# A change to a kernel

A Trainium2 kernel in raw Bass. Each change is traced through the code before it is run; then its result is given, and at the end why.

## The inputs

From the reference program:

~~~python
kernel_name = 'mk_rec_standalone_d1_rec_r8_6c65bb'
~~~

The reference program's inputs, by name, type and shape:

~~~text
r_dense_x: float32 [512, 13]
r_cat_idx: int32 [512, 26]
L0_rec_emb_table: float32 [26, 12500, 128]
L0_rec_Wd1: float32 [13, 512]
L0_rec_bd1: float32 [512]
L0_rec_Wd2: float32 [512, 256]
L0_rec_bd2: float32 [256]
L0_rec_Wdf: float32 [256, 128]
L0_rec_bdf: float32 [128]
L0_rec_Wt1: float32 [479, 1024]
L0_rec_bt1: float32 [1024]
L0_rec_Wt2: float32 [1024, 1024]
L0_rec_bt2: float32 [1024]
L0_rec_Wt3: float32 [1024, 512]
L0_rec_bt3: float32 [512]
L0_rec_Wt4: float32 [512, 256]
L0_rec_bt4: float32 [256]
L0_rec_Wo: float32 [256, 1]
L0_rec_bo: float32 [1]
~~~

## The kernel

This version passes the check below. Parts that the changes do not touch are left out, as marked.

~~~python
import concourse.bass as bass
from concourse import mybir
from contextlib import ExitStack
F32 = mybir.dt.float32
F32R = mybir.dt.float32r
I32 = mybir.dt.int32
U32 = mybir.dt.uint32
ALU = mybir.AluOpType
ACT = mybir.ActivationFunctionType
P = 128
N_CAT, N_CONT, E, VOCAB = 26, 13, 128, 12500
BATCH = 512
TILES = BATCH // P
BOT = [N_CONT, 512, 256, E]
NZ = N_CAT + 1
HALF = NZ // 2
PAIRS = NZ * HALF
PAIR_CHUNKS = 3
IC = NZ // PAIR_CHUNKS
PC = IC * HALF
TOP = [PAIRS + E, 1024, 1024, 512, 256]
M1, M2, M3 = (n // P for n in TOP[1:4])
HALF2 = TOP[2] // 2
Q = 4
GROUPS = P // Q
SQ = 32
SETS = 4
SET = P // SETS
BF = P // SET
SET_BLOCKS = 6
BLOCKS = N_CAT
SET_COLUMNS = TILES * SETS * SET_BLOCKS
GROUP_BLOCKS = [4, 3, 4, 2, 4, 3, 4, 1, 1]
NG = len(GROUP_BLOCKS)
GROUP_FROM = [sum(GROUP_BLOCKS[:g]) for g in range(NG)]
ACT_ZT, DVE_ZT = 8, 7
ACT_GROUPS = (0, 2, 4, 6)
RING = 34
PRODUCTS_1, PRODUCTS_2, PRODUCTS_3 = 6 * PAIR_CHUNKS, 6 * M1, 3 * M2
FEATURES_1 = [{6: [0]}] * 3 + [{}]
FEATURES_2 = [{3: [1], 18: [2], 28: [3], 46: [4]}] * 3 + [{}]
FEATURES_3 = [{1: [5], 7: [6], 9: [7], 12: [8]}] * 3 + [{}]
GRAMS_2 = [{10: 0, 34: 1}] * 3 + [{}]
GRAMS_3 = [{5: 2, 14: 3}] * 3 + [{}]
TURN_3_IN_1, LAYER_4_IN_1 = 3, 6
SUMS = 5
FIRST_CHUNKS = 2
FIRST_PAIRS = PRODUCTS_3 - 3
ACT_ROWS = IC
FIRST_COLUMNS = 2 * SET_BLOCKS
TURN_1, TURN_1B = PRODUCTS_1 - 5, 4
TURN_2 = PRODUCTS_2 // 2 + 6
TURN_2B = 4
TURNS = 5
LAST_TURN = 7
LOADS = [("w2", 0), ("w2", 1), ("w2", 2), ("w1", 0), ("w1", 1), ("w1", 2)] + [("w2", k) for k in range(3, M1)] + [("w3", k) for k in range(0, M2, 2)]
LOADS_12 = PAIR_CHUNKS + M1
IN_FLIGHT = 3
WHOLE_SPLITS = LOADS_12 - 1
SPLITS = [(name, k, 0, TOP[1]) for name, k in LOADS[:WHOLE_SPLITS]]
SPLITS += [("w2", M1 - 1, h * 512, 512) for h in range(2)]
SPLITS += [("w3", k, 0, 512) for k in range(M2)]
SPLITS_1 = 1 + SPLITS.index(("w1", 2, 0, TOP[1]))
SPLITS_H0, SPLITS_H1 = WHOLE_SPLITS + 4, WHOLE_SPLITS + 8
def split_of_w2(k):
    return max(n for n, s in enumerate(SPLITS) if s[0:2] == ("w2", k))
COLS = {}
_at = 0
# ... lines 69 to 71 left out
N_SMALL = _at
ROW2, ROW3, ROW4, ROWO = 0, TOP[2], TOP[2] + TOP[3], TOP[2] + TOP[3] + TOP[4]
N_ROWS = ROWO + TOP[4]
ROW1 = N_ROWS
def block_column(t, i):
    u, i = divmod(BLOCKS * t + i, BLOCKS // 2)
    if i == SET_BLOCKS:
        return SET_COLUMNS + u
    return 2 * SET_BLOCKS * u + (i if i < SET_BLOCKS else i - 1)
def group_of(i):
    return max(g for g in range(NG) if GROUP_FROM[g] <= i)
def at_least(engine, sem, n):
    if n > 0:
        engine.wait_ge(sem, n)
def build(nc, x_t, cat_idx, emb, small, rows_in, wd1, wd2, wdf, wt1, wt2, wt3, wt4, out):
    ctx = ExitStack()
    with ctx:
        def sb(name, shape, dt=F32, where=ctx):
            return where.enter_context(nc.sbuf_tensor(name, shape, dt))
        def pb(name, shape, dt=F32):
            return ctx.enter_context(nc.psum_tensor(name, shape, dt))
        def sem(name):
            return ctx.enter_context(nc.semaphore(name))
# ... lines 95 to 106 left out
        bc = sb("bc", [P, N_ROWS])
# ... lines 108 to 111 left out
        raw = sb("raw", [P, 2, HALF2])
# ... lines 113 to 116 left out
        ident = sb("ident", [P, P])
        row_of = sb("row_of", [P, TILES * BLOCKS], I32)
        a3 = sb("a3", [P, M3, P])
# ... lines 120 to 136 left out
            quarter = sb("quarter", [P, 1], where=start)
# ... lines 138 to 145 left out
        tp = pb("tp", [P, 2, 512])
        gp = pb("gp", [P, 4, 512])
        mp = pb("mp", [P, 2, 512])
# ... lines 149 to 183 left out
        l2_ready = sem("l2_ready")
        a2_hi = sem("a2_hi")
        a2_lo = sem("a2_lo")
        l3_ready = sem("l3_ready")
        raw_ready = sem("raw_ready")
        turned = sem("turned")
        a3_ready = sem("a3_ready")
        a4_act = sem("a4_act")
        a4_dve = sem("a4_dve")
        l4_ready = sem("l4_ready")
        z4_ready = sem("z4_ready")
        logits_ready = sem("logits_ready")
        logits_turned = sem("logits_turned")
        probs_ready = sem("probs_ready")
        out_done = sem("out_done")
        def bias(name, m):
            return sm[:, COLS[name] + m:COLS[name] + m + 1]
        def sums_of(t, i):
            return mp[:, (SUMS * t + i) % 2, :]
        def last_turned(k0, k1):
            return tp[:, 1, 0:P] if k0 == 2 else tp[:, 0, (k0 % 3) * P:(k0 % 3 + k1 - k0) * P]
        def pairs_by_chunk(c0, c1):
            return gp[0:PC, 1 + c0:1 + c1, 0:P]
        def grams_by_column(i0, i1):
            return gp[:, 0:2, :].rearrange("p k (g j) -> p j (k g)", j=SQ)[:, i0:i1, :]
        def pairs_of(i0, n):
            flat = xb[:].rearrange("p a b -> p (a b)")
            return bass.AP(tensor=flat.tensor, offset=flat.offset + (SQ + 1) * i0 + SQ, ap=[list(flat.ap[0]), [SQ + 1, n], [SQ, HALF]])
        def zt_features(j, f0, f1):
            return zt[:].rearrange("p g q f -> p (g q) f")[:, SET * (j % 2):SET * (j % 2 + 1), f0:f1]
        def transposed(g, n0, nf):
            return gp[:, 2 + g % 2, n0 * SET:(n0 + nf) * SET].rearrange("p (f r) -> p r f", f=nf)
        def split_weights(n):
            name, k, c, size = SPLITS[n]
            if name == "w1":
                return [w[0:PC, k, :] for w in (w1, w1l)]
            if name == "w2":
                return [w[:, k, c:c + size] for w in (w2, w2l)]
            return [w[:, k, :] for w in (w3, w3l)]
        def split_bank(n):
            if n >= WHOLE_SPLITS:
                return mp[:, 0 if SPLITS_H0 <= n < SPLITS_H1 else 1, :]
            rows_of = PC if SPLITS[n][0] == "w1" else P
            return tp[:].rearrange("p k n -> p (k n)")[0:rows_of, :]
        block = ctx.enter_context(nc.Block())
        @block.sync
        def _(sp):
            sp.dma_start(idx[:], cat_idx).then_inc(idx_in, 16)
            sp.dma_start(wd1_sb[:], wd1).then_inc(bottom_in, 16)
            sp.dma_start(xc[:], x_t).then_inc(bottom_in, 16)
            sp.dma_start(sm[:], small).then_inc(small_in, 16)
# ... lines 235 to 237 left out
            def load_to_split(n):
                name, k = LOADS[n]
                if name == "w1":
                    dst, src = w1[0:PC, k, :], wt1[k * PC:(k + 1) * PC, :]
                elif name == "w2":
                    dst, src = w2[:, k, :], wt2[k * P:(k + 1) * P, :]
                else:
                    dst, src = w3[:, k:k + 2, :].rearrange("p k n -> p (k n)"), wt3[:, k // 2, :]
                sp.dma_start(dst, src).then_inc(w_in[n], 16)
            load_to_split(0)
            sp.dma_start(w1d[:], wt1[PAIRS:PAIRS + E, :]).then_inc(w1d_in, 16)
            load_to_split(1)
            sp.dma_start(bt1[:], bass.AP(tensor=rows_in.tensor, offset=rows_in.offset + ROW1, ap=[[0, P], [1, TOP[1]]])).then_inc(bt1_in, 16)
            for n in range(2, LOADS_12):
                if n >= IN_FLIGHT:
# ... lines 253 to 257 left out
            sp.wait_ge(w_in[LOADS_12], 16)
            sp.dma_start(bc[:], bass.AP(tensor=rows_in.tensor, offset=rows_in.offset, ap=[[0, P], [1, N_ROWS]])).then_inc(rows_sem, 16)
            for n in range(LOADS_12 + 2, len(LOADS)):
                sp.wait_ge(w_in[n - 1], 16)
# ... lines 262 to 272 left out
        def _(pool):
            pool.iota(step[:], pattern=[[0, SETS * TILES], [VOCAB, SET_BLOCKS]], base=0, channel_multiplier=0).then_inc(step_made, 1)
            pool.memset(ident[:], 0.0).then_inc(ident_made, 1)
            pool.wait_ge(ident_made, 1)
            pool.affine_select(out=ident[:], in_=ident[:], compare_op=ALU.not_equal, fill=1.0, base=0,
# ... lines 278 to 293 left out
        def _(pe):
            def bottom():
                pe.wait_ge(bottom_in, 32)
                n = 0
                for m in range(4):
                    at_least(pe, bot_out, n - 1)
                    pe.matmul(mp[:, n % 2, :], wd1_sb[:, m * P:(m + 1) * P], xc[:], start=True, stop=True).then_inc(bot_ready, 1)
                    n += 1
                pe.wait_ge(wd2_in, 32)
                for m in range(2):
                    at_least(pe, bot_out, n - 1)
                    for k in range(4):
                        if m == 0:
                            pe.wait_ge(bot_out, k + 1)
                        last = pe.matmul(mp[:, n % 2, :], wd2_sb[:, k, m * P:(m + 1) * P], h1[:, k, :], start=(k == 0), stop=(k == 3))
                    last.then_inc(bot_ready, 1)
                    n += 1
                for k in range(2):
                    pe.wait_ge(bot_out, 4 + k + 1)
                    last = pe.matmul(mp[:, n % 2, :], wdf_sb[:, k, :], h2[:, k, :], start=(k == 0), stop=(k == 1))
                last.then_inc(bot_ready, 1)
            def dense_products(n):
                t, h = divmod(n, 2)
                if n == 0:
                    pe.wait_ge(bot_out, 7)
                elif n >= 2:
                    pe.wait_ge(pre_out, n - 1)
                pe.matmul(mp[:, (n + 1) % 2, :], dense_t[:, t * P:(t + 1) * P], w1d[:, h * 512:(h + 1) * 512], start=True, stop=True).then_inc(pre_ready, 1)
            def transpose_features(t, g):
                i0, nb = GROUP_FROM[g], GROUP_BLOCKS[g]
                pe.wait_ge(gathered[t % 2][g], 16 * nb * (t // 2 + 1))
                if g == 2:
                    pe.wait_ge(zt_act, ACT_ZT * t + 1)
                elif g == 3:
                    pe.wait_ge(zt_dve, DVE_ZT * t + 2)
                elif g == 4:
                    pe.wait_ge(zt_act, ACT_ZT * t + 3)
                elif g == 5:
                    pe.wait_ge(zt_dve, DVE_ZT * t + 3)
                elif g == 6:
                    pe.wait_ge(zt_act, ACT_ZT * t + 5)
                elif g == 7:
                    pe.wait_ge(zt_dve, DVE_ZT * t + 5)
                elif g == 8:
                    pe.wait_ge(zt_act, ACT_ZT * t + 7)
                for n in range(nb):
                    last = pe.transpose(gp[:, 2 + g % 2, n * P:(n + 1) * P], rows[:, (BLOCKS * t + i0 + n) % RING, :], ident[:])
                last.then_inc(ft_ready, 1)
            def grams(t, j):
                pe.wait_ge(zt_act, ACT_ZT * t + 2 * (j + 1))
                pe.wait_ge(zt_dve, DVE_ZT * t + (1, 3, 4, 7)[j])
                for g in range(GROUPS // SETS * j, GROUPS // SETS * (j + 1)):
                    for q in range(Q):
                        c = SQ * (g % 16)
                        last = pe.matmul(gp[SQ * q:SQ * (q + 1), g // 16, c:c + NZ], zt[:, g % 16, q, :], zt[:, g % 16, q, 0:NZ], start=True, stop=True)
                last.then_inc(gram_ready, 1)
            def transpose_pairs(t, chunks):
                for c in chunks:
                    if c == 0:
                        pe.wait_ge(xp_act, t + 1)
                        pe.wait_ge(xb_ready, 2 * (t + 1))
                    if c > 0:
                        pe.wait_ge(xp_dve, 2 * t + c)
                    src = xp[:, IC * c:IC * (c + 1), :].rearrange("p i d -> p (i d)")
                    pe.transpose(pairs_by_chunk(c, c + 1)[:, 0, :], src, ident[:]).then_inc(pairs_ready, 1)
            def layer_1(t):
                for n in range(PRODUCTS_1):
                    if n == 2 * PAIR_CHUNKS:
                        pe.wait_ge(xt_lo, t + 1)
                    for g in FEATURES_1[t].get(n, ()):
                        transpose_features(t + 1, g)
                    if n == 0:
                        if t == 0:
                            pe.wait_ge(w_lo, SPLITS_1)
                            pe.wait_ge(pre_out, 2 * TILES)
                        pe.wait_ge(xt_hi, PAIR_CHUNKS * t + 1)
                    if n in (2, 4):
                        pe.wait_ge(xt_hi, PAIR_CHUNKS * t + n // 2 + 1)
                    if n == TURN_3_IN_1 and t > 0:
                        turn(t - 1, 4)
                    if n == LAYER_4_IN_1 and t > 0:
                        layer_4(t - 1)
                    if n == TURN_1:
                        if t == 0:
                            pe.wait_ge(w_lo, WHOLE_SPLITS)
                        turn(t, 0)
                    h, r = divmod(n, PRODUCTS_1 // 2)
                    c, part = (r // 2, r % 2) if r < 2 * PAIR_CHUNKS else (r - 2 * PAIR_CHUNKS, 2)
                    a, w = ((xth, w1h), (xth, w1l), (xtl, w1h))[part]
                    last = pe.matmul(sums_of(t, h), a[0:PC, c, :], w[0:PC, c, h * 512:(h + 1) * 512], start=(r == 0), stop=(r == PRODUCTS_1 // 2 - 1))
                    if r == PRODUCTS_1 // 2 - 1:
                        last.then_inc(l1_ready, 1)
            def turn(t, i):
                pe.wait_ge(raw_ready, TURNS * t + i + 1)
                for c in range(4):
                    last = pe.transpose(tp[:, i % 2, c * P:(c + 1) * P], raw[:, i % 2, c * P:(c + 1) * P], ident[:])
                last.then_inc(turned, 1)
            def layer_2(t):
                for n in range(PRODUCTS_2):
                    for g in FEATURES_2[t].get(n, ()):
                        transpose_features(t + 1, g)
                    if n in GRAMS_2[t]:
                        grams(t + 1, GRAMS_2[t][n])
                    if n == TURN_1B:
                        turn(t, 1)
                    if n == TURN_2:
                        turn(t, 2)
                    h, k, part = n // (3 * M1), n % (3 * M1) // 3, n % 3
                    if t == 0 and h == 0 and part == 0:
                        pe.wait_ge(w_lo, 1 + split_of_w2(k))
                    if t == 0 and n == PRODUCTS_2 // 2:
                        pe.wait_ge(w_lo, SPLITS_H0)
                    cols = slice(h * HALF2, (h + 1) * HALF2)
                    if h == 0 and k % 4 == 0 and part == 0:
                        pe.wait_ge(a1_hi, 2 * t + k // 4 + 1)
                    if h == 0 and k % 4 == 0 and part == 2:
                        pe.wait_ge(a1_lo, 2 * t + k // 4 + 1)
                    a, w = ((a1h, w2h), (a1h, w2l), (a1l, w2h))[part]
                    last = pe.matmul(sums_of(t, 2 + h), a[:, k, :], w[:, k, cols], start=(k == 0 and part == 0), stop=(k == M1 - 1 and part == 2))
                    if k == M1 - 1 and part == 2:
                        last.then_inc(l2_ready, 1)
            def layer_3(t):
                if t == 0:
                    pe.wait_ge(w_lo, SPLITS_H1)
                for n in range(PRODUCTS_3):
                    if t == 0 and n == 3 * SPLITS[SPLITS_H1][1]:
                        pe.wait_ge(w_lo, len(SPLITS))
                    for g in FEATURES_3[t].get(n, ()):
                        transpose_features(t + 1, g)
                    if n in GRAMS_3[t]:
                        grams(t + 1, GRAMS_3[t][n])
                    if n == TURN_2B:
                        turn(t, 3)
                    if n == FIRST_PAIRS:
                        transpose_pairs(t + 1, range(FIRST_CHUNKS))
                    k, part = n // 3, n % 3
                    if k % 4 == 0 and part == 0:
                        pe.wait_ge(a2_hi, 2 * t + k // 4 + 1)
                    if k % 4 == 0 and part == 2:
                        pe.wait_ge(a2_lo, 2 * t + k // 4 + 1)
                    a, w = ((a2h, w3h), (a2h, w3l), (a2l, w3h))[part]
                    last = pe.matmul(sums_of(t, 4), a[:, k, :], w[:, k, :], start=(n == 0), stop=(n == PRODUCTS_3 - 1))
                last.then_inc(l3_ready, 1)
            def last_layer_3(t):
                for half in range(2):
                    for h in range(2):
                        for n in range(PRODUCTS_3 // 2):
                            if half == 0 and h == 1 and n == 0:
                                turn(t, 3)
                            if half == 1 and h == 1 and n == LAST_TURN:
                                last_turn(t, 0)
                                last_turn(t, 1)
                            k, part = 4 * half + n // 3, n % 3
                            if h == 0 and n == 0:
                                pe.wait_ge(a2_hi, 2 * t + half + 1)
                            if h == 0 and n == 2:
                                pe.wait_ge(a2_lo, 2 * t + half + 1)
                            a, w = ((a2h, w3h), (a2h, w3l), (a2l, w3h))[part]
                            last = pe.matmul(gp[:, 2 + h, 0:TOP[3] // 2], a[:, k, :], w[:, k, h * 2 * P:(h + 1) * 2 * P],
                                             start=(half == 0 and n == 0), stop=(half == 1 and n == PRODUCTS_3 // 2 - 1))
                        if half == 1:
                            last.then_inc(l3_ready, 1)
            def last_turn(t, k):
                pe.wait_ge(raw_ready, TURNS * t + 4 + (1 if k < 2 else k))
                pe.transpose(last_turned(k, k + 1), raw[:, 0, k * P:(k + 1) * P], ident[:]).then_inc(turned, 1)
            def layer_4(t):
                if t == 0:
                    pe.wait_ge(w4_in, 16)
                for k in range(M3):
                    if k == 0:
                        pe.wait_ge(a3_ready, t + 1)
                    last = pe.matmul(tp[:, 1, 0:TOP[4]], a3[:, k, :], w4[:, k, :], start=(k == 0), stop=(k == M3 - 1))
                last.then_inc(l4_ready, 1)
            def last_layer_4(t):
                for k in range(M3):
                    pe.wait_ge(a3_ready, t + (1 if k < 2 else k))
                    for m in range(2):
                        last = pe.matmul(mp[:, m, 0:P], w4[:, k, m * P:(m + 1) * P], a3[:, k, :], start=(k == 0), stop=(k == M3 - 1))
                        if k == M3 - 1:
                            last.then_inc(l4_ready, 1)
                        if k < 2 and m == 1 - k:
                            last_turn(t, 2 + k)
            def turn_logits():
                pe.wait_ge(logits_ready, TILES - 1)
                pe.transpose(gp[:, 0, 0:P], logits[:], ident[:]).then_inc(logits_turned, 1)
            def last_logits():
                for m in range(2):
                    pe.wait_ge(a4_act if m == 0 else a4_dve, 1)
                    last = pe.matmul(gp[0:1, 1, 0:P], sm[:, COLS["Wo"] + m:COLS["Wo"] + m + 1], a4[:, m, :], start=(m == 0), stop=(m == 1))
                last.then_inc(logits_turned, 1)
            def keep_warm(n):
                pe.matmul(mp[:, 1, 0:n], ident[:], w1d[:, 0:n], start=True, stop=True)
            bottom()
            pe.wait_ge(ident_made, 2)
# ... lines 488 to 492 left out
            transpose_features(0, 2)
            grams(0, 0)
            transpose_features(0, 3)
            dense_products(2)
            grams(0, 1)
            transpose_features(0, 4)
            for m in range(3, 5):
                dense_products(m)
            transpose_features(0, 5)
            dense_products(5)
            grams(0, 2)
            dense_products(6)
            dense_products(7)
# ... lines 506 to 510 left out
            transpose_features(0, 8)
            grams(0, 3)
            keep_warm(512)
            keep_warm(512)
            transpose_pairs(0, range(PAIR_CHUNKS))
            keep_warm(256)
            for t in range(TILES - 1):
                layer_1(t)
                layer_2(t)
                layer_3(t)
                transpose_pairs(t + 1, range(FIRST_CHUNKS, PAIR_CHUNKS))
            t = TILES - 1
            layer_1(t)
            layer_2(t)
            turn_logits()
            last_layer_3(t)
            last_layer_4(t)
            last_logits()
        @block.scalar
        def _(sc):
            def high_part(n):
                name, k = LOADS[n]
                if name == "w1":
                    weights, high = w1[0:PC, k, :], w1h[0:PC, k, :]
                elif name == "w2":
                    weights, high = w2[:, k, :], w2h[:, k, :]
                else:
                    weights, high = [w[:, k:k + 2, :].rearrange("p k n -> p (k n)") for w in (w3, w3h)]
                sc.wait_ge(w_in[n], 16)
                sc.copy(high, weights)
            def middle_part(n):
                at_least(sc, w_lo, n)
                if n == WHOLE_SPLITS:
                    sc.wait_ge(raw_ready, 2)
                if n == SPLITS_H0:
                    sc.wait_ge(raw_ready, 3)
                if n == SPLITS_H1:
                    sc.wait_ge(raw_ready, 4)
                sc.copy(split_bank(n).bitcast(F32R), split_weights(n)[0]).then_inc(w_mid, 1)
            def split_hi(n):
                high_part(n)
                middle_part(n)
            def bottom_out(n):
                name, m, dst = (("bd1", n, h1[:, n, :]) if n < 4 else ("bd2", n - 4, h2[:, n - 4, :]) if n < 6 else ("bdf", 0, dense_t[:]))
                sc.wait_ge(bot_ready, n + 1)
                sc.activation(dst, mp[:, n % 2, :], ACT.Relu, bias=bias(name, m)).then_inc(bot_out, 1)
            def features(t, g):
                j = g // 2
                sc.wait_ge(ft_ready, NG * t + g + 1)
                at_least(sc, gram_ready, SETS * t + j - 1)
                sc.copy(zt_features(j, 0, 16), transposed(g, 0, 16)).then_inc(zt_act, 1)
                if t == 0 and g == 0:
                    sc.wait_ge(bot_out, 7)
                n = GROUPS // SETS
                sc.copy(zt[:, n * (j % 2):n * (j % 2 + 1), :, N_CAT].rearrange("p g q -> p q g"),
                        dense_t[:, t * P:(t + 1) * P].rearrange("p (q g) -> p q g", q=Q)[:, :, n * j:n * (j + 1)]).then_inc(zt_act, 1)
            def pairs_out(t):
                sc.wait_ge(xb_ready, 2 * t + 1)
                sc.copy(xb[:, NZ:NZ + HALF, :], xb[:, 0:HALF, :]).then_inc(xb_again, 1)
                sc.wait_ge(xb_ready, 2 * (t + 1))
                sc.copy(xp[:, 0:ACT_ROWS, :], pairs_of(0, ACT_ROWS)).then_inc(xp_act, 1)
                for c in range(PAIR_CHUNKS):
                    sc.wait_ge(pairs_ready, PAIR_CHUNKS * t + c + 1)
                    sc.copy(xth[0:PC, c, :], pairs_by_chunk(c, c + 1)[:, 0, :]).then_inc(xt_hi, 1)
            def layer_1_hi(t, h):
                sc.wait_ge(turned, TURNS * t + h + 1)
                sc.activation(a1h[:, 4 * h:4 * h + 4, :].rearrange("p m b -> p (m b)"), tp[:, h, :], ACT.Relu).then_inc(a1_hi, 1)
            def layer_2_hi(t, h):
                sc.wait_ge(turned, TURNS * t + 2 + h + 1)
                sc.activation(a2h[:, 4 * h:4 * h + 4, :].rearrange("p m b -> p (m b)"), tp[:, h, :], ACT.Relu).then_inc(a2_hi, 1)
            def relu_3(t):
                sc.wait_ge(turned, TURNS * t + 5)
                sc.activation(a3[:].rearrange("p m b -> p (m b)"), tp[:, 0, :], ACT.Relu).then_inc(a3_ready, 1)
            def sigmoid():
                sc.wait_ge(logits_turned, 1)
                sc.activation(probs[:], gp[0:TILES - 1, 0, 0:P], ACT.Sigmoid, bias=sm[0:TILES - 1, COLS["bo"]:COLS["bo"] + 1]).then_inc(probs_ready, 1)
            def last_sigmoid():
                sc.wait_ge(logits_turned, 2)
                sc.activation(last_probs[:], gp[0:1, 1, 0:P], ACT.Sigmoid, bias=sm[0:1, COLS["bo"]:COLS["bo"] + 1]).then_inc(probs_ready, 1)
            sc.wait_ge(ident_made, 2)
            sc.activation(table_warm[:], ident[:, 0:1], ACT.Sigmoid)
            sc.wait_ge(small_in, 16)
            for n in range(4):
# ... lines 594 to 614 left out
            for t in range(TILES - 1):
# ... lines 616 to 623 left out
                for n in range(PRODUCTS_2):
# ... lines 625 to 631 left out
                    for g in FEATURES_2[t].get(n, ()):
                        if g in ACT_GROUPS:
                            features(t + 1, g)
                    if n == PRODUCTS_2 // 2 - 1 and t == 0:
                        high_part(LOADS_12 + 1)
                        middle_part(SPLITS_H0)
                        high_part(LOADS_12 + 2)
                    if n == TURN_2:
                        layer_2_hi(t, 0)
                        if t == 0:
                            middle_part(SPLITS_H0 + 1)
                            middle_part(SPLITS_H0 + 2)
                            middle_part(SPLITS_H0 + 3)
                            high_part(LOADS_12 + 3)
                for n in range(PRODUCTS_3):
                    for g in FEATURES_3[t].get(n, ()):
                        if g in ACT_GROUPS:
                            features(t + 1, g)
                    if n == TURN_2B:
                        if t == 0:
                            middle_part(SPLITS_H1)
                        layer_2_hi(t, 1)
                        if t == 0:
                            middle_part(SPLITS_H1 + 1)
                pairs_out(t + 1)
                relu_3(t)
            t = TILES - 1
            layer_1_hi(t, 0)
            layer_1_hi(t, 1)
            layer_2_hi(t, 0)
            sigmoid()
            layer_2_hi(t, 1)
            for k0, k1 in ((0, 2), (2, 3), (3, 4)):
                sc.wait_ge(turned, TURNS * t + 4 + k1)
                sc.activation(a3[:, k0:k1, :].rearrange("p m b -> p (m b)"), last_turned(k0, k1), ACT.Relu).then_inc(a3_ready, 1)
            sc.wait_ge(l4_ready, t + 1)
            sc.activation(a4[:, 0, :], mp[:, 0, 0:P], ACT.Relu, bias=bias("bt4", 0)).then_inc(a4_act, 1)
            last_sigmoid()
        @block.vector
        def _(ve):
            for k in range(BF):
                ve.memset(quarter[SET * k:SET * (k + 1), :], float(k * VOCAB)).then_inc(base_made, 1)
                ve.memset(base[SET * k:SET * (k + 1), SET_COLUMNS:], (BF * SET_BLOCKS + k % 2) * VOCAB).then_inc(base_made, 1)
            ve.wait_ge(step_made, 1)
            ve.wait_ge(base_made, 2 * BF)
            ve.tensor_scalar(base[:, 0:SET_COLUMNS], step[:], float(BF), quarter[:], ALU.mult, ALU.add).then_inc(base_made, 1)
            ve.wait_ge(idx_in, 16)
            ve.wait_ge(base_made, 2 * BF + 1)
            for n, cols in enumerate((slice(0, FIRST_COLUMNS), slice(FIRST_COLUMNS, TILES * BLOCKS))):
                ve.tensor_scalar(idx_clip[:, cols], idx[:, cols], float(-VOCAB), float(VOCAB - 1), ALU.max, ALU.min).then_inc(idx_step, 1)
                ve.wait_ge(idx_step, 4 * n + 1)
                ve.tensor_scalar(idx_neg[:, cols], idx_clip[:, cols], 0.0, float(VOCAB), ALU.is_lt, ALU.mult).then_inc(idx_step, 1)
                ve.tensor_tensor(idx[:, cols], idx_clip[:, cols], base[:, cols], ALU.add).then_inc(idx_step, 1)
                ve.wait_ge(idx_step, 4 * n + 3)
                ve.tensor_tensor(row_of[:, cols], idx[:, cols], idx_neg[:, cols], ALU.add).then_inc(idx_step, 1)
            ve.memset(zt[:, :, :, NZ:SQ], 0.0).then_inc(zeroed, 1)
            ve.memset(logits[:], 0.0).then_inc(zeroed, 1)
            def split_lo(n):
                weights, low = split_weights(n)
                ve.wait_ge(w_mid, n + 1)
                ve.tensor_tensor(low, weights, split_bank(n), ALU.subtract).then_inc(w_lo, 1)
            def dense_products_out(n):
                t, h = divmod(n, 2)
                if n == 0:
                    ve.wait_ge(bt1_in, 16)
                ve.wait_ge(pre_ready, n + 1)
                ve.tensor_tensor(pre[:, t, h * 512:(h + 1) * 512], mp[:, (n + 1) % 2, :], bt1[:, h * 512:(h + 1) * 512], ALU.add).then_inc(pre_out, 1)
            def features(t, g):
                j = min(g // 2, SETS - 1)
                ve.wait_ge(ft_ready, NG * t + g + 1)
                if g % 4 == 1:
                    at_least(ve, gram_ready, SETS * t + j - 1)
                    ve.tensor_copy(zt_features(j, 16, N_CAT), transposed(g, 0, 10)).then_inc(zt_dve, 1)
                    at_least(ve, gram_ready, SETS * t + j)
                    ve.tensor_copy(zt_features(j + 1, 24, N_CAT), transposed(g, 10, 2)).then_inc(zt_dve, 1)
                else:
                    f0, nf = {3: (16, 8), 7: (16, 4), 8: (20, 4)}[g]
                    at_least(ve, gram_ready, SETS * t + j - 1)
                    ve.tensor_copy(zt_features(j, f0, f0 + nf), transposed(g, 0, nf)).then_inc(zt_dve, 1)
            def turn_sums(t):
                ve.wait_ge(gram_ready, SETS * (t + 1))
                for i0, i1 in ((0, HALF), (HALF, NZ)):
                    ve.transpose(xb[:, i0:i1, :], grams_by_column(i0, i1)).then_inc(xb_ready, 1)
                ve.wait_ge(xb_ready, 2 * (t + 1))
                ve.wait_ge(xb_again, t + 1)
                for i0, i1 in ((ACT_ROWS, FIRST_CHUNKS * IC), (FIRST_CHUNKS * IC, NZ)):
                    ve.tensor_copy(xp[:, i0:i1, :], pairs_of(i0, i1 - i0)).then_inc(xp_dve, 1)
            def pairs_lo(t):
                ve.wait_ge(xt_hi, PAIR_CHUNKS * (t + 1))
                ve.tensor_tensor(xtl[0:PC, :, :], pairs_by_chunk(0, PAIR_CHUNKS), xth[0:PC, :, :].bitcast(F32), ALU.subtract).then_inc(xt_lo, 1)
            def layer_1_sum(t, h):
                ve.wait_ge(l1_ready, 2 * t + h + 1)
                ve.tensor_tensor(raw[:, h, :], sums_of(t, h), pre[:, t, h * 512:(h + 1) * 512], ALU.add).then_inc(raw_ready, 1)
            def layer_1_lo(t, h):
                ve.wait_ge(a1_hi, 2 * t + h + 1)
                ve.scalar_tensor_tensor(out=a1l[:, 4 * h:4 * h + 4, :].rearrange("p m b -> p (m b)"), in0=tp[:, h, :], scalar=0.0,
                                        in1=a1h[:, 4 * h:4 * h + 4, :].rearrange("p m b -> p (m b)").bitcast(F32),
                                        op0=ALU.max, op1=ALU.subtract).then_inc(a1_lo, 1)
            def layer_2_sum(t, h):
                ve.wait_ge(l2_ready, 2 * t + h + 1)
                ve.tensor_tensor(raw[:, h, :], sums_of(t, 2 + h), bc[:, ROW2 + h * HALF2:ROW2 + (h + 1) * HALF2], ALU.add).then_inc(raw_ready, 1)
            def layer_2_lo(t, h):
                ve.wait_ge(a2_hi, 2 * t + h + 1)
                ve.scalar_tensor_tensor(out=a2l[:, 4 * h:4 * h + 4, :].rearrange("p m b -> p (m b)"), in0=tp[:, h, :], scalar=0.0,
                                        in1=a2h[:, 4 * h:4 * h + 4, :].rearrange("p m b -> p (m b)").bitcast(F32),
                                        op0=ALU.max, op1=ALU.subtract).then_inc(a2_lo, 1)
            def layer_3_sum(t):
                ve.wait_ge(l3_ready, t + 1)
                ve.tensor_tensor(raw[:, 0, :], sums_of(t, 4), bc[:, ROW3:ROW3 + TOP[3]], ALU.add).then_inc(raw_ready, 1)
            def last_layers(t):
                ve.wait_ge(l4_ready, t + 1)
                ve.tensor_tensor(z4[:, 0, :], tp[:, 1, 0:TOP[4]], bc[:, ROW4:ROW4 + TOP[4]], ALU.add).then_inc(z4_ready, 1)
                ve.wait_ge(z4_ready, t + 1)
                ve.scalar_tensor_tensor(out=z4[:, 1, :], in0=z4[:, 0, :], scalar=0.0, in1=bc[:, ROWO:ROWO + TOP[4]], op0=ALU.max,
                                        op1=ALU.mult, accum_out=logits[:, t:t + 1]).then_inc(logits_ready, 1)
            for n in range(3):
                split_lo(n)
            features(0, 1)
# ... lines 750 to 770 left out
            for t in range(TILES - 1):
# ... lines 772 to 779 left out
                for n in range(PRODUCTS_2):
                    if n == TURN_1B:
# ... lines 782 to 784 left out
                        if t == 0:
                            for k in range(WHOLE_SPLITS + 1, SPLITS_H0):
                                split_lo(k)
                            ve.wait_ge(rows_sem, 16)
# ... lines 789 to 792 left out
                            features(t + 1, g)
                    if n == TURN_2:
                        if t == 0:
                            split_lo(SPLITS_H0)
                        layer_2_lo(t, 0)
                        if t == 0:
                            for k in range(SPLITS_H0 + 1, SPLITS_H1):
                                split_lo(k)
                layer_2_sum(t, 1)
                for n in range(PRODUCTS_3):
                    for g in FEATURES_3[t].get(n, ()):
                        if g not in ACT_GROUPS:
                            features(t + 1, g)
                    if n == TURN_2B:
                        if t == 0:
                            split_lo(SPLITS_H1)
                        layer_2_lo(t, 1)
                        if t == 0:
                            split_lo(SPLITS_H1 + 1)
                turn_sums(t + 1)
                layer_3_sum(t)
                pairs_lo(t + 1)
                last_layers(t)
            t = TILES - 1
            layer_1_sum(t, 0)
            layer_1_lo(t, 0)
            layer_1_sum(t, 1)
            layer_1_lo(t, 1)
            for h in range(2):
                layer_2_sum(t, h)
                layer_2_lo(t, h)
            for k0, k1 in ((0, 2), (2, 3), (3, 4)):
                ve.wait_ge(l3_ready, t + k0 // 2 + 1)
                ve.tensor_tensor(raw[:, 0, k0 * P:k1 * P], gp[:, 2 + k0 // 2, (k0 % 2) * P:((k1 - 1) % 2 + 1) * P],
                                 bc[:, ROW3 + k0 * P:ROW3 + k1 * P], ALU.add).then_inc(raw_ready, 1)
            ve.wait_ge(l4_ready, t + 2)
            ve.tensor_scalar(a4[:, 1, :], mp[:, 1, 0:P], bias("bt4", 1), 0.0, ALU.add, ALU.max).then_inc(a4_dve, 1)
def pair_rows():
    rows = []
    for i in range(NZ):
        for d in range(1, HALF + 1):
            lo, hi = sorted((i, (i + d) % NZ))
            rows.append(lo * (2 * NZ - lo - 1) // 2 + hi - lo - 1)
    return rows
def by_partition(w):
    return w.reshape(-1, P, w.shape[1]).transpose(1, 0, 2).reshape(P, -1)
def kernel(**inputs):
    import numpy as np
    import concourse.bacc as bacc
    from concourse.bass_utils import run_bass_kernel_spmd as run
    a = {k.replace("L0_rec_", ""): np.asarray(v) for k, v in inputs.items()}
    small = np.concatenate([np.broadcast_to(a[n], (P, 1)) if n == "bo" else a[n].reshape(-1, P).T for n in COLS], axis=1)
    order = pair_rows() + list(range(PAIRS, PAIRS + E))
    by_set = a["r_cat_idx"].reshape(TILES, Q, SETS, GROUPS // SETS, N_CAT).transpose(0, 2, 3, 1, 4).reshape(TILES, SETS, SET, N_CAT)
    blocks = by_set[..., :BF * SET_BLOCKS].reshape(TILES, SETS, SET, SET_BLOCKS, BF).transpose(4, 2, 0, 1, 3).reshape(P, -1)
    shared = by_set[..., BF * SET_BLOCKS:].reshape(2 * TILES, 2, SET, 2).transpose(1, 3, 2, 0).reshape(P, -1)
    laid_out = {
        "x_t": a["r_dense_x"].T, "cat_idx": np.concatenate([blocks, shared], axis=1), "emb": a["emb_table"], "small": small,
        "rows": np.concatenate([a[n].reshape(1, -1) for n in ("bt2", "bt3", "bt4", "Wo", "bt1")], axis=1), "wd1": a["Wd1"], "wd2": by_partition(a["Wd2"]), "wdf": by_partition(a["Wdf"]),
        "wt1": a["Wt1"][order], "wt2": a["Wt2"], "wt3": by_partition(a["Wt3"]).reshape(P, M2 // 2, -1), "wt4": by_partition(a["Wt4"]),
    }
    nc = bacc.Bacc("TRN2", target_bir_lowering=False, num_devices=1, dynamic_dma_scratch_size=8192)
    arrays, args = {}, []
    for name, x in laid_out.items():
        x = np.ascontiguousarray(x)
        arrays[f"in_{name}"] = x
        args.append(nc.dram_tensor(f"in_{name}", x.shape, mybir.dt.from_np(x.dtype), kind="ExternalInput").ap())
    args.append(nc.dram_tensor("out_0", (BATCH, 1), F32, kind="ExternalOutput").ap())
# ... lines 861 to 864 left out
~~~

## The check

Each version is built for the chip and then run in the instruction-level simulator with its race detector on. The run must end, and the outputs must be finite and agree with the reference within bounds. A version can fail by a data race, a semaphore race, a deadlock, NaN or inf, wrong values, a read of memory that it has not written, or a refusal by the build. The simulator fills memory that was never written with NaN and refuses most reads of bytes that still belong to an earlier tile.

## Change 1, to the kernel above

~~~diff
--- before.py
+++ after.py
@@ -39,19 +39,19 @@
 PRODUCTS_1, PRODUCTS_2, PRODUCTS_3 = 6 * PAIR_CHUNKS, 6 * M1, 3 * M2
 FEATURES_1 = [{6: [0]}] * 3 + [{}]
 FEATURES_2 = [{3: [1], 18: [2], 28: [3], 46: [4]}] * 3 + [{}]
-FEATURES_3 = [{1: [5], 7: [6], 9: [7], 12: [8]}] * 3 + [{}]
+FEATURES_3 = [{2: [5], 24: [6], 31: [7], 40: [8]}] * 3
 GRAMS_2 = [{10: 0, 34: 1}] * 3 + [{}]
-GRAMS_3 = [{5: 2, 14: 3}] * 3 + [{}]
-TURN_3_IN_1, LAYER_4_IN_1 = 3, 6
+GRAMS_3 = [{14: 2}] * 3
+HALVES_3, QUARTER_3 = 2 * PRODUCTS_3, PRODUCTS_3 // 2
 SUMS = 5
 FIRST_CHUNKS = 2
-FIRST_PAIRS = PRODUCTS_3 - 3
+CHUNKS_IN_4 = 3
 ACT_ROWS = IC
 FIRST_COLUMNS = 2 * SET_BLOCKS
 TURN_1, TURN_1B = PRODUCTS_1 - 5, 4
 TURN_2 = PRODUCTS_2 // 2 + 6
-TURN_2B = 4
-TURNS = 5
+TURN_2B, TURN_3 = 10, 40
+TURNS = 6
 LAST_TURN = 7
 LOADS = [("w2", 0), ("w2", 1), ("w2", 2), ("w1", 0), ("w1", 1), ("w1", 2)] + [("w2", k) for k in range(3, M1)] + [("w3", k) for k in range(0, M2, 2)]
 LOADS_12 = PAIR_CHUNKS + M1
@@ -200,6 +200,8 @@
             return sm[:, COLS[name] + m:COLS[name] + m + 1]
         def sums_of(t, i):
             return mp[:, (SUMS * t + i) % 2, :]
+        def sums_of_3(t, h):
+            return mp[:, (SUMS * t + 4 + h) % 2, 0:2 * P]
         def last_turned(k0, k1):
             return tp[:, 1, 0:P] if k0 == 2 else tp[:, 0, (k0 % 3) * P:(k0 % 3 + k1 - k0) * P]
         def pairs_by_chunk(c0, c1):
@@ -221,8 +223,10 @@
                 return [w[:, k, c:c + size] for w in (w2, w2l)]
             return [w[:, k, :] for w in (w3, w3l)]
         def split_bank(n):
+            if n >= SPLITS_H1:
+                return tp[:, 0, :]
             if n >= WHOLE_SPLITS:
-                return mp[:, 0 if SPLITS_H0 <= n < SPLITS_H1 else 1, :]
+                return mp[:, 0 if n >= SPLITS_H0 else 1, :]
             rows_of = PC if SPLITS[n][0] == "w1" else P
             return tp[:].rearrange("p k n -> p (k n)")[0:rows_of, :]
         block = ctx.enter_context(nc.Block())
@@ -369,10 +373,6 @@
                         pe.wait_ge(xt_hi, PAIR_CHUNKS * t + 1)
                     if n in (2, 4):
                         pe.wait_ge(xt_hi, PAIR_CHUNKS * t + n // 2 + 1)
-                    if n == TURN_3_IN_1 and t > 0:
-                        turn(t - 1, 4)
-                    if n == LAYER_4_IN_1 and t > 0:
-                        layer_4(t - 1)
                     if n == TURN_1:
                         if t == 0:
                             pe.wait_ge(w_lo, WHOLE_SPLITS)
@@ -415,8 +415,10 @@
             def layer_3(t):
                 if t == 0:
                     pe.wait_ge(w_lo, SPLITS_H1)
-                for n in range(PRODUCTS_3):
-                    if t == 0 and n == 3 * SPLITS[SPLITS_H1][1]:
+                for n in range(HALVES_3):
+                    quarter, r = divmod(n, QUARTER_3)
+                    h, k, part = quarter % 2, M2 // 2 * (quarter // 2) + r // 3, r % 3
+                    if t == 0 and h == 0 and part == 0 and k == SPLITS[SPLITS_H1][1]:
                         pe.wait_ge(w_lo, len(SPLITS))
                     for g in FEATURES_3[t].get(n, ()):
                         transpose_features(t + 1, g)
@@ -424,16 +426,26 @@
                         grams(t + 1, GRAMS_3[t][n])
                     if n == TURN_2B:
                         turn(t, 3)
-                    if n == FIRST_PAIRS:
-                        transpose_pairs(t + 1, range(FIRST_CHUNKS))
-                    k, part = n // 3, n % 3
-                    if k % 4 == 0 and part == 0:
-                        pe.wait_ge(a2_hi, 2 * t + k // 4 + 1)
-                    if k % 4 == 0 and part == 2:
-                        pe.wait_ge(a2_lo, 2 * t + k // 4 + 1)
+                    if n == TURN_3:
+                        turn_3(t, 0)
+                    if h == 0 and r == 0:
+                        pe.wait_ge(a2_hi, 2 * t + quarter // 2 + 1)
+                    if h == 0 and r == 2:
+                        pe.wait_ge(a2_lo, 2 * t + quarter // 2 + 1)
                     a, w = ((a2h, w3h), (a2h, w3l), (a2l, w3h))[part]
-                    last = pe.matmul(sums_of(t, 4), a[:, k, :], w[:, k, :], start=(n == 0), stop=(n == PRODUCTS_3 - 1))
-                last.then_inc(l3_ready, 1)
+                    last = pe.matmul(sums_of_3(t, h), a[:, k, :], w[:, k, h * 2 * P:(h + 1) * 2 * P],
+                                     start=(quarter < 2 and r == 0), stop=(quarter >= 2 and r == QUARTER_3 - 1))
+                    if quarter >= 2 and r == QUARTER_3 - 1:
+                        last.then_inc(l3_ready, 1)
+                grams(t + 1, SETS - 1)
+                turn_3(t, 1)
+            def turn_3(t, h):
+                pe.wait_ge(raw_ready, TURNS * t + 4 + h + 1)
+                if h == 1:
+                    pe.wait_ge(a3_ready, 2 * t + 1)
+                for c in range(2 * h, 2 * h + 2):
+                    last = pe.transpose(tp[:, 0, c * P:(c + 1) * P], raw[:, 0, c * P:(c + 1) * P], ident[:])
+                last.then_inc(turned, 1)
             def last_layer_3(t):
                 for half in range(2):
                     for h in range(2):
@@ -460,13 +472,15 @@
                 if t == 0:
                     pe.wait_ge(w4_in, 16)
                 for k in range(M3):
-                    if k == 0:
-                        pe.wait_ge(a3_ready, t + 1)
+                    if k % 2 == 0:
+                        pe.wait_ge(a3_ready, 2 * t + k // 2 + 1)
+                    if k == CHUNKS_IN_4:
+                        transpose_pairs(t + 1, range(FIRST_CHUNKS))
                     last = pe.matmul(tp[:, 1, 0:TOP[4]], a3[:, k, :], w4[:, k, :], start=(k == 0), stop=(k == M3 - 1))
                 last.then_inc(l4_ready, 1)
             def last_layer_4(t):
                 for k in range(M3):
-                    pe.wait_ge(a3_ready, t + (1 if k < 2 else k))
+                    pe.wait_ge(a3_ready, 2 * t + (1 if k < 2 else k))
                     for m in range(2):
                         last = pe.matmul(mp[:, m, 0:P], w4[:, k, m * P:(m + 1) * P], a3[:, k, :], start=(k == 0), stop=(k == M3 - 1))
                         if k == M3 - 1:
@@ -518,6 +532,7 @@
                 layer_1(t)
                 layer_2(t)
                 layer_3(t)
+                layer_4(t)
                 transpose_pairs(t + 1, range(FIRST_CHUNKS, PAIR_CHUNKS))
             t = TILES - 1
             layer_1(t)
@@ -545,7 +560,7 @@
                 if n == SPLITS_H0:
                     sc.wait_ge(raw_ready, 3)
                 if n == SPLITS_H1:
-                    sc.wait_ge(raw_ready, 4)
+                    sc.wait_ge(a2_lo, 1)
                 sc.copy(split_bank(n).bitcast(F32R), split_weights(n)[0]).then_inc(w_mid, 1)
             def split_hi(n):
                 high_part(n)
@@ -578,9 +593,9 @@
             def layer_2_hi(t, h):
                 sc.wait_ge(turned, TURNS * t + 2 + h + 1)
                 sc.activation(a2h[:, 4 * h:4 * h + 4, :].rearrange("p m b -> p (m b)"), tp[:, h, :], ACT.Relu).then_inc(a2_hi, 1)
-            def relu_3(t):
-                sc.wait_ge(turned, TURNS * t + 5)
-                sc.activation(a3[:].rearrange("p m b -> p (m b)"), tp[:, 0, :], ACT.Relu).then_inc(a3_ready, 1)
+            def relu_3(t, h):
+                sc.wait_ge(turned, TURNS * t + 4 + h + 1)
+                sc.activation(a3[:, 2 * h:2 * h + 2, :].rearrange("p m b -> p (m b)"), tp[:, 0, 2 * h * P:2 * (h + 1) * P], ACT.Relu).then_inc(a3_ready, 1)
             def sigmoid():
                 sc.wait_ge(logits_turned, 1)
                 sc.activation(probs[:], gp[0:TILES - 1, 0, 0:P], ACT.Sigmoid, bias=sm[0:TILES - 1, COLS["bo"]:COLS["bo"] + 1]).then_inc(probs_ready, 1)
@@ -643,7 +658,7 @@
                             middle_part(SPLITS_H0 + 2)
                             middle_part(SPLITS_H0 + 3)
                             high_part(LOADS_12 + 3)
-                for n in range(PRODUCTS_3):
+                for n in range(HALVES_3):
                     for g in FEATURES_3[t].get(n, ()):
                         if g in ACT_GROUPS:
                             features(t + 1, g)
@@ -653,8 +668,9 @@
                         layer_2_hi(t, 1)
                         if t == 0:
                             middle_part(SPLITS_H1 + 1)
+                relu_3(t, 0)
+                relu_3(t, 1)
                 pairs_out(t + 1)
-                relu_3(t)
             t = TILES - 1
             layer_1_hi(t, 0)
             layer_1_hi(t, 1)
@@ -735,9 +751,10 @@
                 ve.scalar_tensor_tensor(out=a2l[:, 4 * h:4 * h + 4, :].rearrange("p m b -> p (m b)"), in0=tp[:, h, :], scalar=0.0,
                                         in1=a2h[:, 4 * h:4 * h + 4, :].rearrange("p m b -> p (m b)").bitcast(F32),
                                         op0=ALU.max, op1=ALU.subtract).then_inc(a2_lo, 1)
-            def layer_3_sum(t):
-                ve.wait_ge(l3_ready, t + 1)
-                ve.tensor_tensor(raw[:, 0, :], sums_of(t, 4), bc[:, ROW3:ROW3 + TOP[3]], ALU.add).then_inc(raw_ready, 1)
+            def layer_3_sum(t, h):
+                cols = slice(2 * h * P, 2 * (h + 1) * P)
+                ve.wait_ge(l3_ready, 2 * t + h + 1)
+                ve.tensor_tensor(raw[:, 0, cols], sums_of_3(t, h), bc[:, ROW3 + cols.start:ROW3 + cols.stop], ALU.add).then_inc(raw_ready, 1)
             def last_layers(t):
                 ve.wait_ge(l4_ready, t + 1)
                 ve.tensor_tensor(z4[:, 0, :], tp[:, 1, 0:TOP[4]], bc[:, ROW4:ROW4 + TOP[4]], ALU.add).then_inc(z4_ready, 1)
@@ -799,7 +816,7 @@
                             for k in range(SPLITS_H0 + 1, SPLITS_H1):
                                 split_lo(k)
                 layer_2_sum(t, 1)
-                for n in range(PRODUCTS_3):
+                for n in range(HALVES_3):
                     for g in FEATURES_3[t].get(n, ()):
                         if g not in ACT_GROUPS:
                             features(t + 1, g)
@@ -809,8 +826,10 @@
                         layer_2_lo(t, 1)
                         if t == 0:
                             split_lo(SPLITS_H1 + 1)
+                    if n == HALVES_3 - QUARTER_3:
+                        layer_3_sum(t, 0)
+                layer_3_sum(t, 1)
                 turn_sums(t + 1)
-                layer_3_sum(t)
                 pairs_lo(t + 1)
                 last_layers(t)
             t = TILES - 1
@@ -822,7 +841,7 @@
                 layer_2_sum(t, h)
                 layer_2_lo(t, h)
             for k0, k1 in ((0, 2), (2, 3), (3, 4)):
-                ve.wait_ge(l3_ready, t + k0 // 2 + 1)
+                ve.wait_ge(l3_ready, 2 * t + k0 // 2 + 1)
                 ve.tensor_tensor(raw[:, 0, k0 * P:k1 * P], gp[:, 2 + k0 // 2, (k0 % 2) * P:((k1 - 1) % 2 + 1) * P],
                                  bc[:, ROW3 + k0 * P:ROW3 + k1 * P], ALU.add).then_inc(raw_ready, 1)
             ve.wait_ge(l4_ready, t + 2)
~~~

### Trace

1. Hunks in order.
- Constants: `FEATURES_3`, `GRAMS_3` re-placed with three entries; `HALVES_3` = 48, `QUARTER_3` = 12, `TURN_2B` = 10, `TURN_3` = 40, `TURNS` = 6; the in-layer-1 constants go.
- `sums_of_3`: mp bank (5t+4+h)%2, 256 columns.
- `split_bank`: splits from `SPLITS_H1` use tp bank 0.
- `layer_1`: loses turn 4 and layer 4.
- `layer_3`: 48 half-width products, `grams(t + 1, SETS - 1)`, `turn_3`.
- `layer_4`, `last_layer_4`: new `a3_ready` counts, pairs inside; `layer_4(t)` called after `layer_3(t)`.
- ACT: `middle_part` waits on `a2_lo`; `relu_3` in halves, before `pairs_out`.
- DVE: `layer_3_sum` in halves, before `turn_sums`; last tile's `l3_ready` base is 2t.

2. Names and lengths. M2 = 8, so `PRODUCTS_3` = 24. Does a three-entry `FEATURES_3` overrun? Printed uses are in `layer_3` and the ACT and DVE loops over `range(TILES - 1)`, so t is 0..2. In range. Printed uses of the removed constants are all in the diff. Left-out lines are not judged.

3. Order of k and h. n=0..11: h=0, k=0..3; 12..23: h=1, k=0..3; 24..35: h=0, k=4..7; 36..47: h=1, k=4..7. `start` falls at n=0 and 12, in different mp banks, so neither clears the other's bits. `stop` falls at 35 and 47, each with an `l3_ready` increment. All eight k reach both halves.

4. mp reuse. t=0: h=0 uses bank 0, last used by layer 2 sum 0 and by splits 14..17. `turn(t, 2)` waited raw_ready 3 and `pe.wait_ge(w_lo, SPLITS_H1)` waits 18; both readers are done. h=1 uses bank 1, still read by `layer_2_sum(t, 1)`. Can n=12 start early? `turn(t, 3)` at n=10 waits raw_ready 6t+4, before n=12. At t=1 the banks are 1 and 0, with layer 2 on 1 and 0 again. Then `layer_1(t+1)` h=0 writes bank (5t+5)%2, layer 3's second bank. Its reader is `layer_3_sum(t, 1)`, and `turn_3(t, 1)` waits raw_ready 6t+6 before `layer_4` and `layer_1(t+1)`. `layer_3_sum(t, 0)` reads one bank while PE fills the other, so no collision.

5. Splits in tp bank 0. SPLITS: 0..9 whole, 10 and 11 the w2 halves, 12..19 w3 rows 0..7; `SPLITS_H0` = 14, `SPLITS_H1` = 18. `middle_part(18)` writes tp bank 0, which held `turn(0, 2)`. Its readers are `layer_2_hi(0, 0)` and `layer_2_lo(0, 0)`; `sc.wait_ge(a2_lo, 1)` covers the second, which itself waited on the first. Meanwhile `turn(0, 3)` and `layer_2_hi(0, 1)` use bank 1. `middle_part(19)` waits w_lo 19, so DVE has read split 18. Next PE writer: `turn_3(0, 0)` at n=40. PE waits w_lo 20 when h=0, part=0, k=6, which is n=30. That also precedes the first read of w3 rows 6 and 7, whose high part ACT wrote earlier through `high_part(LOADS_12 + 3)`.

6. Can that sequence deadlock at t=0? ACT at n=10: middle 18 (needs w_lo 18 and a2_lo 1, both from DVE at `TURN_2`), `layer_2_hi(0, 1)` (turned 4, PE n=10), middle 19 (w_lo 19). DVE: `features(1, 5)` (PE n=2), then split 18, `layer_2_lo(0, 1)`, split 19. PE needs a2_hi 2 at n=24, a2_lo 2 at n=26, w_lo 20 at n=30. Every wait looks backward.

7. Feature groups. Group 5 at n=2 waits zt_dve +3, given by group 3 in layer 2. `grams(t+1, 2)` at n=14 waits zt_act +6 (groups 0, 2, 4) and zt_dve +4 (group 5's first copy). Group 5's second copy waits gram_ready for grams 0 and 1, both in layer 2. Group 6 (n=24) waits zt_act +5; group 7 (n=31) waits zt_dve +5, two of which are group 5's; group 8 (n=40) waits zt_act +7. Grams 3 after the loop waits 8 and 7, all given without grams 3. DVE order is 5, 7, `layer_3_sum(t, 0)` at 36, then 8. PE at n=40 transposes group 8 first, then waits raw_ready 6t+5, which DVE supplies before its own group 8. No cycle.

8. `turn_3` and `relu_3`. `turn_3(t, 0)` overwrites tp bank 0 columns 0..255; a2_lo 2t+1, waited at n=2, released them. `relu_3(t, 0)` waits turned 6t+5. Could the second half's transposes collide with that read in the same bank? `pe.wait_ge(a3_ready, 2 * t + 1)` prevents it. `relu_3(t, 1)` waits 6t+6. raw bank 0: `layer_3_sum(t, 0)` writes after l3_ready 2t+1, later on PE than `turn(t, 2)`, and matmuls complete in program order by the Trainium skill's page "TensorE: Matmul & The Clock Gate". The second sum writes columns 256..511, after PE has read 0..255 at n=40. `layer_1_sum(t+1, 0)` waits l1_ready, after both transposes.

9. `layer_4`. It writes tp bank 1, previously `turn(t, 3)`, released by a2_lo 2t+2 at n=26. Inside its open group, `transpose_pairs` writes gp banks 1 and 2 only, so tp's bits survive. gp bank 1 was read by `turn_sums`, covered by the xb_ready wait; bank 2 held group 8, covered by zt_dve 7 in grams 3; bank 3 held group 7, likewise. After layer 4, `last_layers(t)` reads tp bank 1; the next writer is `turn(t+1, 1)`, waiting raw_ready 6(t+1)+2, produced by DVE after `last_layers`. tp bank 0 is next written by `turn(t+1, 0)`, after a3_ready 2t+2.

10. End-of-tile cycle test. ACT: `relu_3` 0, 1, then `pairs_out`. DVE: sum 1, `turn_sums`, `pairs_lo`, `last_layers`. PE: grams 3, turn_3(1), layer 4 k=0..2, pair chunks 0 and 1, k=3, chunk 2. DVE waits xb_again from ACT, which follows `relu_3(t, 1)`, which needs only turn_3(1) and raw_ready 6t+6, before `turn_sums`. PE chunk waits need xp_act and xp_dve, available by then. `pairs_lo` needs chunk 2, which needs no result from it. Closed.

11. Last tile, t=3. Earlier tiles give raw_ready 18, turned 18, a3_ready 6, l3_ready 6, l4_ready 3. `last_turn` waits raw 23, 24, 25: DVE gives 4 + 3. ACT waits turned 24, 25, 26: four turns, then pieces 0+1, 2, 3. `last_layer_4` waits a3_ready 7, 7, 8, 9. DVE waits l3_ready 7, 8, 8. l4_ready 4 and 5 are unchanged. `turn_logits` waits logits_ready 3 from tiles 0..2. All agree.

12. Operands: 256-column matmuls stay in one bank, ACT and DVE read fp32 PSUM, and bc column slices match `ROW3`. Each touched semaphore has one incrementing engine, so no wait can be met by a foreign increment.

13. Weighing: no fault followed from the printed lines. The riskiest new access is the second half's transposes into tp bank 0 beside `relu_3(t, 0)`, closed by `pe.wait_ge(a3_ready, 2 * t + 1)`; next is the split bank in tp, closed by `sc.wait_ge(a2_lo, 1)` and the w_lo 20 wait at n=30. Left-out ACT, DVE, Pool and SP lines carry the remaining risk. The forecast is a pass.

Verdict before the run: it passes the check (chance of passing: 90 in 100).

### Result

The version passed the check. It also gave the right result on a Trainium2 chip.

## Why change 1 passed

A near version failed with a data race:

~~~text
PsumBankConflict: PSUM bank conflict (core 0): PE WRITE(tp) and the earlier Activation READ(tp) both use PSUM bank 0, partitions 0-31, and nothing orders them: the earlier instruction is Activation instruction #69 and engine PE is only synchronized with Activation instructions through #68.
Prior Instruction I-2083 : ACT Activation wait:S[turned]>=5 out=[dt.float32@a3_set:[[512, 128], [1, 256]]] in=[dt.float32@tp_set:[[1024, 128], [1, 256]], 0, 1, 0] func=ActivationFunctionType.Relu  update:S[a3_ready]++1
[cut]
~~~

From that version to this one:

~~~diff
--- before.py
+++ after.py
@@ -442,4 +442,6 @@
             def turn_3(t, h):
                 pe.wait_ge(raw_ready, TURNS * t + 4 + h + 1)
+                if h == 1:
+                    pe.wait_ge(a3_ready, 2 * t + 1)
                 for c in range(2 * h, 2 * h + 2):
                     last = pe.transpose(tp[:, 0, c * P:(c + 1) * P], raw[:, 0, c * P:(c + 1) * P], ident[:])
~~~

The change cuts the layer 3 turn and its Relu into halves that share tp bank 0. `turn_3(t, 0)` writes columns 0 to 255, and ACT's `relu_3(t, 0)` reads them while PE goes on towards `turn_3(t, 1)`, which writes columns 256 to 511. The columns are disjoint, but the bank and the partitions are the same. The raw_ready wait orders PE only behind DVE's second sum, not behind ACT. What orders PE behind that read is `pe.wait_ge(a3_ready, 2 * t + 1)`, met when `relu_3(t, 0)` completes.

The near version lacked exactly those two lines. Its message names the pair's reader: an Activation waiting on turned>=5, 256 columns of tp into a3, which is `relu_3(0, 0)` (6·0+4+0+1 = 5). The message names only a PE write to tp bank 0, but that writer is `turn_3(0, 1)`: it is PE's only write there between `turn_3(0, 0)` and `layer_4(0)`, whose a3_ready wait covers the read.

The deciding rule, in the message and on the skill's page "PSUM — Partial Sum Buffer", is that two engines on one bank and quadrant must be ordered, whatever the columns.

Before the change, one `relu_3` read the whole bank after one turn. The next write there, `turn(t, 0)`, came after `layer_4(t - 1)`, whose a3_ready wait covered the read.

The wait closes no cycle: `relu_3(t, 0)` needs turned 6t+5, given by PE at n=40.

The trace in hindsight. The forecast was right. Step 8 decided it: it asked whether the second half's transposes could collide with `relu_3(t, 0)` in one bank, and closed that with the a3_ready wait, the line the near version lacked. The recount agrees: w_lo 20 at n=30, raw_ready 23, 24, 25 and turned 24, 25, 26 in the last tile. The pass settles the doubts the trace left with unseen ACT, DVE, Pool and SP lines, as far as the check goes; steps 2 and 12 leaned on them for further uses of names and further incrementers. The correct result on a chip is reported separately.

To carry over. When a PSUM transfer between two engines is split into column halves of one bank, check that the writer of the second half waits for the other engine's read of the first half, since disjoint columns do not separate them.
